# A change to a kernel

A Trainium2 kernel in raw Bass. Each change is traced through the code before it is run; then its result is given, and at the end why.

## The inputs

From the reference program:

~~~python
kernel_name = 'mk_early_fusion_embed_d1_tok_img1024_r4_f2f66d'
~~~

The reference program's inputs, by name, type and shape:

~~~text
x: float32 [32, 3, 96, 96]
x_txt: int32 [32, 77]
L0_tok_ln1_g: float32 [768]
L0_tok_ln1_b: float32 [768]
L0_tok_W_proj: float32 [768, 256]
L0_tok_b_proj: float32 [256]
L0_tok_ln2_g: float32 [256]
L0_tok_ln2_b: float32 [256]
L0_tok_cls_token: float32 [1, 1, 256]
L0_tok_pos_emb: float32 [1, 37, 256]
L0_txt_coeff_weight: float32 [50257, 4]
L0_txt_base_embed_weight: float32 [4, 256]
L0_txt_lang_bias: float32 [4, 256]
L0_attn_wq: float32 [256, 256]
L0_attn_wk: float32 [256, 256]
L0_attn_wv: float32 [256, 256]
L0_attn_wo: float32 [256, 256]
L0_ffn_gw1: float32 [64, 256]
L0_ffn_gb1: float32 [64]
L0_ffn_gw2: float32 [8, 64]
L0_ffn_gb2: float32 [8]
L0_ffn_qWm: float32 [256, 256]
L0_ffn_qU: float32 [8, 256, 16]
L0_ffn_qS: float32 [8, 16]
L0_ffn_qV: float32 [8, 16, 256]
L0_ffn_qb: float32 [256]
L0_ffn_kWm: float32 [256, 256]
L0_ffn_kU: float32 [8, 256, 16]
L0_ffn_kS: float32 [8, 16]
L0_ffn_kV: float32 [8, 16, 256]
L0_ffn_kb: float32 [256]
L0_ffn_vWm: float32 [256, 256]
L0_ffn_vU: float32 [8, 256, 16]
L0_ffn_vS: float32 [8, 16]
L0_ffn_vV: float32 [8, 16, 256]
L0_ffn_vb: float32 [256]
L0_ffn_oWm: float32 [256, 256]
L0_ffn_oU: float32 [8, 256, 16]
L0_ffn_oS: float32 [8, 16]
L0_ffn_oV: float32 [8, 16, 256]
L0_ffn_ob: float32 [256]
~~~

## The kernel

This version passes the check below. Parts that the changes do not touch are left out, as marked.

~~~python
from contextlib import ExitStack
import concourse.bass as bass
from concourse import mybir
F32 = mybir.dt.float32
F32R = mybir.dt.float32r
I32 = mybir.dt.int32
U32 = mybir.dt.uint32
ALU = mybir.AluOpType
ACT = mybir.ActivationFunctionType
AX = mybir.AxisListType
B = 32
D = 256
KC = D // 128
# ... lines 14 to 23 left out
G = 4
GT = G * T
# ... lines 26 to 45 left out
COLS = dict(g1=(0, PCH), b1=(PCH, PCH), bias_q=(12, KC), bias_k=(14, KC), bias_v=(16, KC), svals=(18, 4))
# ... lines 47 to 52 left out
    def __init__(self, sem, per_group=1, unit=1, first=0):
        self.sem, self.per_group, self.unit, self.first = sem, per_group, unit, first
    def wait(self, eng, g, n):
        done = self.per_group * (g - self.first) + n + 1
        if done > 0:
            eng.wait_ge(self.sem, self.unit * done)
class LayerEvent:
    def __init__(self, linear, mixture, per_group):
        self.events = (Event(linear, per_group), Event(mixture, per_group, first=NG))
    def of(self, g):
        return self.events[is_mixture(g)]
    def wait(self, eng, g, n):
        self.of(g).wait(eng, g, n)
def is_mixture(g):
    return g >= NG
def sample(g, s):
    return G * (g % NG) + s
def span(g):
    return slice(G * (g % NG), G * (g % NG) + G)
def blocks_of(g):
    return (0, 1) if g == 0 else (g + 1,)
# ... lines 74 to 80 stand in the diff
        ("WARM", 6),
        ("XT", 0), ("QK", 0, 0), ("QK", 0, 1), ("QK", 0, 2), ("QK", 0, 3), ("V", 0, 0), ("S", 0, 0), ("V", 0, 1),
        ("XT", 1),
        ("AV", 0, 0), ("S", 0, 1), ("QK", 1, 0), ("TN", 0, 0), ("QK", 1, 1), ("TC", 0, 0), ("EP", 3),
        ("AV", 0, 1), ("S", 0, 2), ("QK", 1, 2), ("TN", 0, 1), ("ET", 2), ("OUT", 0, 0), ("QK", 1, 3), ("EX", 2, 0),
        ("TC", 0, 1), ("EX", 2, 1), ("EP", 4),
        ("AV", 0, 2), ("S", 0, 3), ("V", 1, 0), ("TN", 0, 2), ("EX", 3, 0), ("OUT", 0, 1), ("EX", 3, 1), ("TC", 0, 2),
        ("AV", 0, 3), ("S", 1, 0), ("V", 1, 1), ("TN", 0, 3), ("OUT", 0, 2), ("EP", 5), ("XT", 2), ("TC", 0, 3),
    ),
    act=(
        ("SPLIT", 0), ("TE", 0), ("ET", 0), ("EX", 0, 0), ("EX", 0, 1), ("EX", 1, 0), ("EX", 1, 1), ("LNX", 0),
        ("XT", 0), ("QK", 0, 0), ("QK", 0, 1), ("QK", 0, 2), ("QK", 0, 3), ("V", 0, 0), ("LNX", 1), ("V", 0, 1),
        ("XT", 1),
        ("AV", 0, 0), ("QK", 1, 0), ("QK", 1, 1), ("TE", 2), ("TC", 0, 0),
        ("AV", 0, 1), ("QK", 1, 2), ("ET", 2), ("QK", 1, 3), ("EX", 2, 0), ("TC", 0, 1), ("EX", 2, 1),
        ("AV", 0, 2), ("V", 1, 0), ("EX", 3, 0), ("EX", 3, 1), ("TC", 0, 2),
        ("AV", 0, 3), ("LNX", 2), ("V", 1, 1), ("XT", 2), ("TC", 0, 3), ("TE", 4),
    ),
    dve=(
        ("ES", 0), ("BASES", 0), ("ES", 1), ("BIAS", 0), ("EA", 0), ("TS", 0, 0), ("EA", 1), ("EZ", 0), ("EZ", 1),
        ("TS", 0, 1), ("ES", 2), ("LN", 0), ("EA", 2), ("LNX", 0), ("REST", 0), ("EZ", 2), ("XT", 0), ("LN", 1), ("QK", 0, 0),
        ("QK", 0, 1), ("QM", 0, 1), ("QK", 0, 2), ("QK", 0, 3), ("SX", 0, 0), ("XT", 1), ("ES", 3),
        ("SX", 0, 1), ("TN", 0, 0), ("TS", 2, 0), ("QK", 1, 0), ("QK", 1, 1), ("TS", 2, 1), ("EA", 3),
        ("SX", 0, 2), ("TN", 0, 1), ("EZ", 3), ("OUT", 0, 0), ("QK", 1, 2), ("QK", 1, 3), ("ES", 4), ("EA", 4),
        ("SX", 0, 3), ("TN", 0, 2), ("OUT", 0, 1), ("LN", 2), ("EZ", 4),
        ("SX", 1, 0), ("TN", 0, 3), ("OUT", 0, 2), ("ES", 5), ("EA", 5), ("XT", 2), ("LN", 3), ("TS", 4, 0), ("TS", 4, 1),
    ),
    pool=(
        ("GA", 0), ("MASK", 0), ("EW", 0), ("EW", 1), ("EV", 0), ("EV", 1), ("EW", 2), ("LN", 0), ("EV", 2),
        ("GA", 2), ("QM", 0, 0), ("LN", 1), ("EW", 3), ("GA", 4),
        ("QM", 1, 0), ("EV", 3), ("QM", 1, 1), ("EW", 4), ("EV", 4), ("LN", 2), ("EW", 5), ("LN", 3),
        ("EV", 5), ("GA", 6),
    ),
)
LINEAR_ORDER = dict(
    pe=(
        ("S", 0, 1), ("AV", 0, 0), ("QK", 1, 0), ("QK", 1, 1), ("TN", 0, 0), ("OUT", -1, 3),
        ("ET", 3),
        ("S", 0, 2), ("AV", 0, 1), ("TC", 0, 0), ("QK", 1, 2), ("QK", 1, 3), ("TN", 0, 1), ("OUT", 0, 0),
        ("EX", 3, 0),
        ("S", 0, 3), ("AV", 0, 2), ("TC", 0, 1), ("V", 1, 0), ("TN", 0, 2), ("OUT", 0, 1), ("EX", 3, 1), ("XT", 2), ("TC", 0, 2),
        ("S", 1, 0), ("AV", 0, 3), ("V", 1, 1), ("TN", 0, 3), ("OUT", 0, 2), ("EP", 5), ("TC", 0, 3),
    ),
    act=(
        ("AV", 0, 0), ("QK", 1, 0), ("QK", 1, 1), ("ET", 3),
        ("AV", 0, 1), ("TC", 0, 0), ("LNX", 2), ("QK", 1, 2), ("QK", 1, 3), ("EX", 3, 0),
        ("AV", 0, 2), ("TC", 0, 1), ("V", 1, 0), ("EX", 3, 1), ("XT", 2), ("TC", 0, 2),
        ("AV", 0, 3), ("V", 1, 1), ("TE", 4), ("TC", 0, 3),
    ),
    dve=(
        ("SX", 0, 1), ("TN", 0, 0), ("OUT", -1, 3), ("QK", 1, 0), ("QK", 1, 1), ("EZ", 4),
        ("SX", 0, 2), ("TN", 0, 1), ("OUT", 0, 0), ("QK", 1, 2), ("QK", 1, 3), ("ES", 5),
        ("SX", 0, 3), ("TN", 0, 2), ("OUT", 0, 1), ("XT", 2), ("TS", 4, 0),
        ("SX", 1, 0), ("TN", 0, 3), ("OUT", 0, 2), ("LN", 3), ("EA", 5), ("TS", 4, 1),
    ),
    pool=(
        ("QM", 1, 0), ("QM", 1, 1), ("EW", 5), ("LN", 3), ("EV", 5), ("GA", 6),
    ),
# ... lines 139 to 176 stand in the diff
        ("AV", 0, 2), ("S", 0, 3), ("TN", 0, 2), ("V", 1, 0), ("M", 1, 0), ("OM", -1, 2), ("TC", 0, 2), ("MT", 1, 0),
        ("M", 1, 1), ("V", 1, 1),
        ("S", 1, 0), ("AV", 0, 3), ("MT", 1, 1), ("TN", 0, 3), ("M", 1, 2), ("OM", -1, 3), ("TC", 0, 3), ("MT", 1, 2),
        ("M", 1, 3),
    ),
    act=(
        ("AV", 0, 0), ("SX", 0, 1), ("QK", 1, 0), ("QK", 1, 1), ("TC", 0, 0),
        ("AV", 0, 1), ("SX", 0, 2), ("QK", 1, 2), ("QK", 1, 3), ("TC", 0, 1),
        ("AV", 0, 2), ("SX", 0, 3), ("V", 1, 0), ("TC", 0, 2), ("V", 1, 1),
# ... lines 186 to 192 stand in the diff
    ),
    pool=(
        ("QM", 1, 0), ("QM", 1, 1), ("KM", 1, 0), ("KM", 1, 1), ("HB", 1),
    ),
)
LAST_ORDER = dict(
    pe=(
        ("AV", 0, 0), ("OV", -1), ("S", 0, 1), ("MT", 0, 3), ("TN", 0, 0), ("OM", -1, 0), ("TC", 0, 0),
        ("AV", 0, 1), ("S", 0, 2), ("OS", 0, 0), ("TN", 0, 1), ("OM", -1, 1), ("TC", 0, 1), ("OM", 0, 0),
        ("AV", 0, 2), ("S", 0, 3), ("OS", 0, 1), ("TN", 0, 2), ("OM", -1, 2), ("TC", 0, 2), ("OM", 0, 1),
        ("AV", 0, 3), ("OS", 0, 2), ("TN", 0, 3), ("OM", -1, 3), ("TC", 0, 3), ("OM", 0, 2), ("OS", 0, 3),
        ("OM", 0, 3),
    ),
    act=(
        ("AV", 0, 0), ("SX", 0, 1), ("TC", 0, 0),
        ("AV", 0, 1), ("SX", 0, 2), ("TC", 0, 1),
        ("AV", 0, 2), ("SX", 0, 3), ("TC", 0, 2),
        ("AV", 0, 3), ("TC", 0, 3),
    ),
    dve=(
        ("OV", -1), ("MX", 0, 3), ("TN", 0, 0), ("OM", -1, 0), ("TC", 0, 0),
        ("OS", 0, 0), ("TN", 0, 1), ("OM", -1, 1), ("TC", 0, 1), ("OM", 0, 0),
        ("OS", 0, 1), ("TN", 0, 2), ("OM", -1, 2), ("TC", 0, 2), ("OM", 0, 1),
        ("OS", 0, 2), ("TN", 0, 3), ("OM", -1, 3), ("TC", 0, 3), ("OM", 0, 2), ("OS", 0, 3), ("OM", 0, 3),
# ... lines 217 to 224 left out
def steps_of(engine):
    for name, n, *args in FIRST_ORDER[engine]:
        yield 0, name, n, args
    for i in range(1, 2 * NG):
        for name, shift, *args in order_of(i, engine):
# ... lines 230 to 235 left out
            elif g < 2 * NG and name not in (LINEAR_ONLY if is_mixture(g) else MIXTURE_ONLY):
                yield i, name, g, args
USES_RING = dict(OS=1, OM=1, OV=1, XT=KC, QK=1, V=1, MT=1, G=1, XV=1, ET=2, EX=1, EP=1)
OFF_RING = {2: ("S", 0)}
def off_ring(name, g):
    return name == "EP" and g in OFF_RING or name == "OM" and g < LAST - 1
# ... lines 242 to 248 left out
def network(nc, A, k, out):
    with ExitStack() as c:
# ... lines 251 to 279 left out
        x_plain = sb("x_plain", [128, KC, GT])
        w_sel = sb("w_sel", [128, 3, G])
        gown = sb("gown", [G, G, 2, R])
        sb("z_rest", [128, 5 * D - KC * GT - 3 * G - SEL])
# ... lines 284 to 321 left out
        xnT = [sb(f"xnT{p}", [128, KC, GT], F32R) for p in range(2)]
        xnT_low = [sb(f"xnT_low{p}", [128, KC, GT], F32R) for p in range(2)]
        with ExitStack() as first:
            expo = [first.enter_context(nc.sbuf_tensor(f"expo{p}", [128, GT], F32)) for p in range(2)]
            relu = [first.enter_context(nc.sbuf_tensor(f"relu{p}", [128, GT], F32)) for p in range(2)]
        ctx_high = sb("ctx_high", [128, KC, GT], F32R)
        ctx_low = sb("ctx_low", [128, KC, GT], F32R)
        full = [[sb(f"{n}_full{p}", [128, KC, GT]) for p in range(2)] for n in "qk"]
        with ExitStack() as first:
            xin = [first.enter_context(nc.sbuf_tensor(f"xin{n}", [128, XIN], F32)) for n in range(RING)]
        half = [[], [sb(f"k_half{p}", [128, KC, 2, GT]) for p in range(2)]]
        xvs = [sb(f"xvs{n}", [128, GT]) for n in range(3)]
        mwide = [sb(f"mwide{p}", [128, SLOTS, T], F32R) for p in range(2)] + mwide_later
        half[0] += [sb(f"q_half{p}", [128, KC, 2, GT]) for p in range(2)]
# ... lines 336 to 353 left out
        pooled = sb("pooled", [128, KC, G])
# ... lines 355 to 377 left out
        xt_filled, xnT_ready, low_ready = event("xt_filled", KC), event("xnT_ready", KC), event("low_ready", KC)
# ... lines 379 to 384 left out
        tn_filled, den_ready = event("tn_filled", G), event("den_ready", G)
        rden_ready, ctx_ready = event("rden_ready", G), event("ctx_ready", G)
        tc_filled, ctxT_ready = event("tc_filled", G), event("ctxT_ready", G)
        out_filled, res_ready = event("out_filled", G), event("res_ready", G)
        def mixture_event(name, per_group=1, unit=1):
            return event(name, per_group, unit, NG)
        khalf_ready = mixture_event("khalf_ready", KC)
        pool_ready, h1_filled = mixture_event("pool_ready", KC), mixture_event("h1_filled")
        h1_ready, lg_filled = mixture_event("h1_ready"), mixture_event("lg_filled")
        top_ready, gate = mixture_event("top_ready", 2), mixture_event("gate", 10)
        gexp_ready = mixture_event("gexp_ready")
        gt_filled, cT_ready = mixture_event("gt_filled"), mixture_event("cT_ready", 4)
        xv_filled, xvs_ready = mixture_event("xv_filled", 3), mixture_event("xvs_ready", 3)
        ov_filled, xvo_high_ready = mixture_event("ov_filled"), mixture_event("xvo_high_ready")
        xvo_ready = mixture_event("xvo_ready", G)
        ctx_high_ready, ctx_low_ready = mixture_event("ctx_high_ready", KC * G), mixture_event("ctx_low_ready", KC * G)
        m_filled, max_done = mixture_event("m_filled", 2 * G), mixture_event("max_done", 2 * G)
        mt_filled, mwide_ready = mixture_event("mt_filled", G), mixture_event("mwide_ready", G)
# ... lines 403 to 409 stand in the diff
        base_loaded, cls_loaded, idx_loaded = sem("base_loaded"), sem("cls_loaded"), sem("idx_loaded")
        gathered = [sem(f"gathered{p}") for p in range(2)]
        consts, ident_ready = sem("consts"), sem("ident_ready")
        two_ready, wg_ready, wsum_filled, wsum_ready = sem("two_ready"), sem("wg_ready"), sem("wsum_filled"), sem("wsum_ready")
        prep, cls_ready, cls_landed = sem("prep"), sem("cls_ready"), sem("cls_landed")
        p_stats, p_aggr, p_var, prs_ready = event("p_stats", 2), event("p_aggr"), event("p_var", 2), event("prs_ready")
        pos_ready = event("pos_ready")
        ep_filled, yt_ready, y_ready = event("ep_filled"), event("yt_ready"), event("y_ready")
        y_stats, y_aggr, y_var, yrs_ready = event("y_stats"), event("y_aggr"), event("y_var"), event("yrs_ready")
        zn_ready, z_ready = event("zn_ready"), event("z_ready")
        z_landed = [sem(f"z_landed{p}") for p in range(2)]
        ts, te, cp_ready = event("ts", 6), event("te"), event("cp_ready", 2)
        et_filled, coefT_ready = event("et_filled", 2), event("coefT_ready", 2)
        ex_filled, text_ready = event("ex_filled", 2), event("text_ready", 2)
        turns = ring_turns()
        def ring(*use):
            return psA[turns[use]]
        def block_bank(blk):
            if blk in OFF_RING:
                return psS[:, 0]
            return ring("EP", blk, 0)
# ... lines 431 to 434 left out
        def out_bank(g, s):
            return psO if off_ring("OM", g) else ring("OM", g, s, 0)
# ... lines 437 to 440 left out
        def run(engine, part, after=None):
            last = None
            for i, name, g, args in steps_of(engine):
                if after is not None and last is not None and i != last and last in after:
                    after[last]()
                last = i
                part[name](g, *args)
        with nc.Block() as block:
            @block.tensor
            def _(pe):
# ... lines 451 to 456 left out
                def next_a(use, event_, g, n):
                    fill(("A", turns[use]), event_, g, n)
                    return ring(*use)
                def split_products(w, w_at, x, x_at, weights_stay):
                    wh, wl = upper[w][w_at], lower[w][w_at]
                    xh, xl = xnT[x][x_at], xnT_low[x][x_at]
# ... lines 463 to 469 left out
                def XT(g):
                    for kc in range(KC):
                        ps = next_a(("XT", g, kc), pool_ready if is_mixture(g) else low_ready, g, kc)
# ... lines 473 to 478 left out
                def QK(g, n):
                    mix = is_mixture(g)
                    ps = next_a(("QK", g, n, 0), full_ready if mix else qk_relu, g, n)
                    tensor, cc = divmod(n, KC)
                    name = "qk"[tensor]
                    if n == 0:
                        low_ready.wait(pe, g, KC - 1)
# ... lines 486 to 498 left out
                    accumulate(ps[:, 0:GT], *products).then_inc(qk_filled.sem, 1)
                def V(g, n):
                    mix = is_mixture(g)
# ... lines 502 to 526 left out
                def S(g, s):
                    mix = is_mixture(g)
                    for p in range(2):
                        fill(("S", p), probs_ready, g, 2 * s + p)
# ... lines 531 to 541 left out
                def M(g, s):
                    for p in range(2):
                        fill(("S", p), max_done, g, 2 * s + p)
# ... lines 545 to 547 left out
                def MT(g, s):
                    ps = next_a(("MT", g, s, 0), mwide_ready, g, s)
                    mpart.wait(pe, g, 2 * s + 1)
                    nc.tensor.transpose(ps[:, 0:T], mrow[s][:].rearrange("p r w -> p (r w)"), ident[0:T, 0:T]
                                        ).then_inc(mt_filled.sem, 1)
                def G_(g, n):
                    if n == 0:
                        ps = next_a(("G", g, n, 0), h1_ready, g, 0)
                        pool_ready.wait(pe, g, KC - 1)
                        accumulate(ps[0:GH, 0:G], *((gw1T[:, kc], pooled[:, kc]) for kc in range(KC))
                                   ).then_inc(h1_filled.sem, 1)
                    elif n == 1:
                        ps = next_a(("G", g, n, 0), top_ready, g, 1)
                        h1_ready.wait(pe, g, 0)
                        nc.tensor.matmul(ps[0:G, 0:E], h1[:], gw2T[:], start=True, stop=True
                                         ).then_inc(lg_filled.sem, 1)
                    else:
                        ps = next_a(("G", g, n, 0), cT_ready, g, 3)
                        gate.wait(pe, g, 9)
                        nc.tensor.transpose(ps[:, 0:G], gwide[:].rearrange("p e r -> p (e r)"), ident[0:G, 0:G])
                        nc.tensor.transpose(ps[:, G:2 * G], gown[:].rearrange("p s k r -> p (s k r)"), ident[0:G, 0:G]
                                            ).then_inc(gt_filled.sem, 1)
# ... lines 570 to 576 stand in the diff
                            rows = v_sel[:, 2 * s:2 * s + 2].rearrange("p i (r c) -> p (i r) c", r=R)
                            mm = nc.tensor.matmul(ps[2 * R * s:2 * R * (s + 1), 0:T],
                                                  rows[:, :, n * KC + kc], x_plain[:, kc, s * T:(s + 1) * T],
                                                  start=kc == 0, stop=kc == KC - 1, skip_group_check=True)
                    mm.then_inc(xv_filled.sem, 1)
                def AV(g, s):
                    fill("O", avT_ready, g, s)
                    if s % 2 == 0:
                        v_ready.wait(pe, g, s // 2)
                    for p in range(2):
                        probs_ready.wait(pe, g, 2 * s + p)
                        for cc in range(KC):
                            for r in (2 * p, 2 * p + 1):
                                for par in range(2):
                                    h = cc * HALF_HEADS + 2 * r + par
                                    mm = nc.tensor.matmul(
                                        psO[VW * (h % 4):VW * (h % 4 + 1), (h // 4) * T:(h // 4 + 1) * T],
                                        v_ext[g % 2][:, s, h], probs[s % 2][:, r * SLOTS + 2 * cc + par],
                                        start=True, stop=True, skip_group_check=True)
# ... lines 596 to 602 left out
                def TC(g, s):
                    if is_mixture(g):
# ... lines 605 to 616 left out
                def OV(g):
                    ps = next_a(("OV", g, 0), xvo_ready, g, G - 1)
# ... lines 619 to 625 left out
                    accumulate(ps[:, 0:GT], *products).then_inc(ov_filled.sem, 1)
                def OUT(g, s):
# ... lines 628 to 642 left out
                def OM(g, s):
                    if off_ring("OM", g):
                        fill("O", res_ready, g, s)
                    else:
                        next_a(("OM", g, s, 0), summed(g), g, s)
# ... lines 648 to 687 left out
                def EX(g, n):
                    ps = next_a(("EX", g, n, 0), text_ready, g, n)
                    coefT_ready.wait(pe, g // 2, g % 2)
                    if g == 0:
                        pe.wait_ge(prep, 7)
                    for i in range(2):
                        first = (G * (g % 2) + 2 * n + i) * TXT
                        mm = nc.tensor.matmul(ps[0:TXT, i * D:(i + 1) * D], coefT[g // 2 % 2][:, first:first + TXT],
                                              bases[:], start=True, stop=True)
                    mm.then_inc(ex_filled.sem, 1)
                pe.wait_ge(ident_ready, 2)
                pe.wait_ge(w_loaded, 16 * 2)
                pe.wait_ge(two_ready, 2)
                accumulate(psO[0:2, 0:D], *((two[:, kc], wraw[:, kc]) for kc in range(PCH))).then_inc(wsum_filled, 1)
                run("pe", dict(EP=EP, ET=ET, EX=EX, XT=XT, QK=QK, V=V, S=S, M=M, MT=MT, G=G_, XV=XV, AV=AV, TN=TN,
                               TC=TC, OV=OV, OS=OS, OUT=OUT, OM=OM, PICK=PICK, WARM=WARM))
            @block.scalar
            def _(act):
# ... lines 706 to 711 stand in the diff
                    ps = ring("QK", g, n, 0)
                    tensor, cc = divmod(n, KC)
                    qk_filled.wait(act, g, n)
                    if is_mixture(g):
                        nc.scalar.activation(full[tensor][g % 2][:, cc], ps[:, 0:GT], ACT.Identity,
                                             bias=bias_qs[:, cc:cc + 1] if tensor == 0 else col("bias_k", cc),
                                             scale=Q_SCALE if tensor == 0 else 1.0
                                             ).then_inc(full_ready.of(g).sem, 1)
                    else:
                        full_ready.wait(act, g, n - 2)
                        nc.scalar.activation(expo[n % 2][:], ps[:, 0:GT], ACT.Exp)
                        nc.scalar.activation(relu[n % 2][:], ps[:, 0:GT], ACT.Relu).then_inc(qk_relu.sem, 1)
                def V(g, n):
                    v_filled.wait(act, g, n)
                    nc.scalar.activation(
                        v_ext[g % 2][:, 2 * n:2 * n + 2, :, 0:HD],
                        ring("V", g, n, 0)[0:T].rearrange("p (b h d) -> p b h d", b=2, h=HEADS), ACT.Copy
                    ).then_inc(v_ready.sem, 1)
                def SX(g, s):
                    if is_mixture(g):
# ... lines 732 to 735 left out
                def G_(g, n):
                    if n == 0:
                        h1_filled.wait(act, g, 0)
                        nc.scalar.activation(h1[0:GH], ring("G", g, n, 0)[0:GH, 0:G], ACT.Relu,
# ... lines 740 to 743 left out
                def AV(g, s):
                    av_filled.wait(act, g, s)
                    nc.scalar.activation(avT[:].rearrange("p g t -> p (g t)"), psO[:, 0:GT], ACT.Copy
                                         ).then_inc(avT_ready.sem, 1)
                def TC(g, s):
                    tc_filled.wait(act, g, s)
                    if not is_mixture(g):
                        nc.scalar.activation(ctxT[:].rearrange("p c t -> p (c t)"), psN[:, 0:KC * T], ACT.Copy
# ... lines 752 to 765 left out
                def ET(g):
                    for n, (first, last) in enumerate(TURNS):
                        et_filled.wait(act, g // 2, n)
                        nc.scalar.activation(coefT[g // 2 % 2][:, first * 128:last * 128],
                                             ring("ET", g, n)[0:3 * NC, 0:(last - first) * 128], ACT.Copy
                                             ).then_inc(coefT_ready.sem, 1)
                def EX(g, n):
                    ex_filled.wait(act, g, n)
                    at = hid[0:TXT, sample(g, 2 * n):sample(g, 2 * n) + 2]
                    nc.scalar.activation(at.rearrange("p b e -> p (b e)"), ring("EX", g, n, 0)[0:TXT], ACT.Copy
                                         ).then_inc(text_ready.sem, 1)
                def split(layer, names):
                    for n in names:
                        nc.scalar.activation(upper[layer + n][:], plain[layer + n][:], ACT.Copy).then_inc(w_upper, 1)
# ... lines 780 to 792 left out
                def split_o():
                    for n in ("mT_o", "vT_o", "uT_o"):
                        nc.scalar.activation(upper[n][:], plain[n][:], ACT.Copy).then_inc(o_upper, 1)
                act.wait_ge(cols_loaded, 16)
                for n, name in enumerate(("g1", "b1")):
                    nc.scalar.activation(two[:, :, n], col(name), ACT.Copy).then_inc(two_ready, 1)
                nc.scalar.mul(bias_qs[:], col("bias_q"), Q_SCALE).then_inc(init_act, 1)
                act.wait_ge(w_loaded, 16 * 2)
                for kc in range(1, PCH, 2):
                    nc.scalar.activation(wg[:, kc], wraw[:, kc], ACT.Copy, scale=col("g1", kc)).then_inc(wg_ready, 1)
                act.wait_ge(wsum_filled, 1)
                nc.scalar.activation(gb_rows[:], psO[0:2, 0:D], ACT.Copy).then_inc(wsum_ready, 1)
                act.wait_ge(wsum_filled, 3)
                nc.scalar.activation(wsum[:], psN[:, 0:D], ACT.Copy).then_inc(wsum_ready, 1)
                act.wait_ge(init_act, 1)
                run("act", dict(XT=XT, QK=QK, V=V, SX=SX, G=G_, AV=AV, TC=TC, LNX=LNX, TE=TE, ET=ET, EX=EX,
# ... lines 809 to 811 left out
            def _(dve):
                def LN(g):
                    if not is_mixture(g):
# ... lines 815 to 826 left out
                    nc.vector.tensor_scalar(ve[:], mv[:, :, 1], LN_EPS, None, ALU.add).then_inc(ln_var.sem, 1)
                    nc.vector.tensor_scalar(mneg[:], mv[:, :, 0], -1.0, None, ALU.mult).then_inc(ln_var.sem, 1)
                def QK(g, n):
                    if not is_mixture(g):
                        tensor, cc = divmod(n, KC)
                        qk_relu.wait(dve, g, n)
                        nc.vector.scalar_tensor_tensor(full[tensor][g % 2][:, cc], expo[n % 2][:], 1.0, relu[n % 2][:],
                                                       ALU.min, ALU.add).then_inc(full_ready.of(g).sem, 1)
                def SX(g, s):
                    if not is_mixture(g):
# ... lines 837 to 842 left out
                def M(g, s):
                    for p in range(2):
                        m_filled.wait(dve, g, 2 * s + p)
                        nc.vector.tensor_reduce(mtop[s][:, 2 * p:2 * p + 2], pair(p), AX.X, ALU.max
                                                ).then_inc(max_done.sem, 1)
                    max_done.wait(dve, g, 2 * s + 1)
                    high = mrow[s][:, :, 0:SLOTS]
                    nc.vector.tensor_copy(high.bitcast(F32R), mtop[s][:]).then_inc(mpart.sem, 1)
                    mpart.wait(dve, g, 2 * s)
                    nc.vector.tensor_tensor(mrow[s][:, :, SLOTS:2 * SLOTS], mtop[s][:], high, ALU.subtract
                                            ).then_inc(mpart.sem, 1)
                def MX(g, s):
                    mt_filled.wait(dve, g, s)
                    nc.vector.tensor_tensor(
                        mwide[s][:], ring("MT", g, s, 0)[:, 0:T].unsqueeze(1).broadcast_to([128, SLOTS, T]),
                        minus_slot[:].unsqueeze(2).broadcast_to([128, SLOTS, T]), ALU.mult
                    ).then_inc(mwide_ready.sem, 1)
                def XT(g):
                    for kc in range(KC):
                        ps = ring("XT", g, kc)
                        xnT_ready.wait(dve, g, kc)
                        nc.vector.tensor_tensor(xnT_low[g % 2][:, kc], ps[:, 0:GT], xnT[g % 2][:, kc].bitcast(F32),
                                                ALU.subtract).then_inc(low_ready.sem, 1)
                        if is_mixture(g):
                            nc.vector.tensor_reduce(pooled[:, kc], ps[:, 0:GT].rearrange("p (s t) -> p s t", s=G),
                                                    AX.X, ALU.add).then_inc(pool_ready.sem, 1)
                def G_(g, n):
                    ps = ring("G", g, n, 0)
                    if n == 1:
                        lg_filled.wait(dve, g, 0)
                        nc.vector.max(top[:], ps[0:G, 0:E]).then_inc(top_ready.sem, 1)
                        top_ready.wait(dve, g, 0)
                        u_selected.wait(dve, g - 1, 2 * G - 1)
                        nc.vector.max_index(topi[:], top[:], ps[0:G, 0:E]).then_inc(top_ready.sem, 1)
                    else:
                        gt_filled.wait(dve, g, 0)
                        nc.vector.tensor_scalar(cT[:, 3, span(g)], ps[:, 0:G], col("svals", 3), None,
                                                ALU.mult).then_inc(cT_ready.sem, 1)
                        u_selected.wait(dve, g, 2 * G - 1)
                        xvs_ready.wait(dve, g - 1, 2)
                        for i in range(3):
                            nc.vector.tensor_scalar(w_sel[:, i], ps[:, G:2 * G], u_sel[g % 2][:, 3 * D + i:3 * D + i + 1],
                                                    None, ALU.mult).then_inc(cT_ready.sem, 1)
                def XV(g, n):
                    xv_filled.wait(dve, g, n)
                    if n == 0:
                        cT_ready.wait(dve, g, 3)
                    nc.vector.tensor_tensor(
                        xvs[n][:].rearrange("p (b t) -> p b t", b=G),
                        ring("XV", g, n, 0)[:, 0:T].unsqueeze(1).broadcast_to([128, G, T]),
                        w_sel[:, n].unsqueeze(2).broadcast_to([128, G, T]), ALU.mult
                    ).then_inc(xvs_ready.sem, 1)
                def TN(g, s):
# ... lines 896 to 898 left out
                    if not is_mixture(g):
                        nc.vector.tensor_scalar(den[:], sums, DEN_EPS, None, ALU.add).then_inc(den_ready.sem, 1)
# ... lines 901 to 906 left out
                def TC(g, s):
                    if is_mixture(g):
                        cols = slice(s * T, (s + 1) * T)
                        ctx_high_ready.wait(dve, g, KC * s + KC - 1)
                        for kc in range(KC):
                            nc.vector.scalar_tensor_tensor(
                                ctx_low[:, kc, cols], psN[:, kc * T:(kc + 1) * T], col("bias_v", kc),
                                ctx_high[:, kc, cols].bitcast(F32), ALU.add, ALU.subtract).then_inc(ctx_low_ready.sem, 1)
                def OV(g):
                    ps = ring("OV", g, 0)
                    ov_filled.wait(dve, g, 0)
                    nc.vector.tensor_tensor(
                        xvo_high[:, 0:GT].rearrange("p (b t) -> p b t", b=G),
                        ps[:, 0:GT].rearrange("p (b t) -> p b t", b=G),
# ... lines 921 to 928 left out
                def OUT(g, s):
                    add_output(g, s, psO)
                def add_output(g, s, bank):
                    hb = hid[:, sample(g, s)]
                    produced(g).wait(dve, g, s)
                    nc.vector.tensor_tensor(hb, bank[0:T, 0:D], hb, ALU.add).then_inc(summed(g).sem, 1)
                def OM(g, s):
# ... lines 936 to 938 left out
                def OS(g, s):
                    ps = ring("OS", g, s, 0)
# ... lines 941 to 952 left out
                def TS(g, n):
# ... lines 954 to 956 left out
                    if n == 0:
                        dve.wait_ge(gathered[q % 2], 16 * GATHERS * (q // 2 + 1))
                        nc.vector.tensor_reduce(cmax[:], at, AX.X, ALU.max).then_inc(ts.sem, 1)
# ... lines 960 to 964 left out
                    nc.vector.tensor_reduce(csum[:], at, AX.X, ALU.add).then_inc(ts.sem, 1)
# ... lines 966 to 978 left out
                def ES(blk):
# ... lines 980 to 988 left out
                    nc.vector.tensor_scalar(pve[:, blk:blk + 1], pmv[:, blk, 1:2], LN_EPS, None, ALU.add
# ... lines 990 to 992 left out
                def EA(blk):
# ... lines 994 to 998 left out
                    nc.vector.scalar_tensor_tensor(yt[:], wsum[:], pneg[:, blk:blk + 1],
                                                   block_bank(blk)[:, 0:D], ALU.mult, ALU.add
# ... lines 1001 to 1005 left out
                    nc.vector.scalar_tensor_tensor(zb[:], yt[:], prs[:, blk:blk + 1], ybias[:], ALU.mult, ALU.add
# ... lines 1007 to 1012 left out
                    nc.vector.tensor_scalar(yve[:, blk:blk + 1], ymv[:, blk, 1:2], LN_EPS, None, ALU.add
                                            ).then_inc(y_var.sem, 1)
                def EZ(blk):
# ... lines 1016 to 1021 left out
                    nc.vector.scalar_tensor_tensor(zb[:], zb[:], yrs[:, blk:blk + 1],
                                                   xin[blk % RING][:, 2 * PD:XIN], ALU.mult, ALU.add
                                                   ).then_inc(z_ready.sem, 1)
                def BASES(_):
# ... lines 1026 to 1029 left out
                    nc.vector.tensor_tensor(b15[:], braw[:, 0], braw[:, 1], ALU.add).then_inc(prep, 1)
# ... lines 1031 to 1033 left out
                    nc.vector.tensor_tensor(cls[:, 0], cls[:, 0], cls[:, 1], ALU.add).then_inc(cls_ready, 1)
# ... lines 1035 to 1037 left out
                    nc.vector.scalar_tensor_tensor(bases[:], b15_high[:].bitcast(F32), blow[:, 0:1], b15[:], ALU.mult, ALU.add
                                                   ).then_inc(prep, 1)
                def BIAS(_):
                    dve.wait_ge(rows_loaded, 16)
                    dve.wait_ge(wsum_filled, 3)
                    nc.vector.tensor_tensor(ybias[:], psO[:, 0:D], row("bproj"), ALU.add).then_inc(wsum_ready, 1)
                def QM(g, cc):
# ... lines 1045 to 1049 left out
                def LNX(g):
                    ln_rstd.wait(dve, g, 1)
                    for s in range(G // 2, G):
                        nc.vector.tensor_scalar(xn[:, s], hid[:, sample(g, s)], rstd[:, s:s + 1], shiftn[:, s:s + 1],
                                                ALU.mult, ALU.add).then_inc(xn_ready.sem, 1)
# ... lines 1055 to 1069 left out
                nc.vector.tensor_reduce(
                    parity[:], ident[:].rearrange("p (r a d) -> p a r d", r=ROW_TILES, a=2), AX.XY, ALU.add
                ).then_inc(init_dve, 1)
                nc.vector.tensor_reduce(
                    minus_slot[:], ident[:].rearrange("p (r w) -> p w r", r=ROW_TILES)[:, 0:2 * SLOTS].rearrange(
                        "p (c w) r -> p w r c", c=2), AX.XY, ALU.add).then_inc(init_dve, 1)
                nc.vector.tensor_reduce(
                    bscale[:], ident[0:3 * NC, 0:3 * NC].rearrange("p (a n) -> p a n", a=3)[:, :, 0:NB], AX.XY, ALU.add
                ).then_inc(prep, 1)
                nc.vector.tensor_reduce(blow[:], ident[0:3 * NC, 2 * NC:3 * NC], AX.X, ALU.add).then_inc(prep, 1)
# ... lines 1080 to 1088 left out
                run("dve", dict(LN=LN, QK=QK, SX=SX, M=M, MX=MX, XT=XT, G=G_, XV=XV, TN=TN, TC=TC, OV=OV, OS=OS, OUT=OUT, OM=OM, TS=TS,
                                ES=ES, EA=EA, EZ=EZ, BASES=BASES, BIAS=BIAS, REST=REST, QM=QM, LNX=LNX),
                    {5: clear_rows})
            @block.gpsimd
            def _(pool):
                def LN(g):
# ... lines 1095 to 1105 left out
                def QM(g, cc):
                    halves(g, 0, cc, qhalf_ready)
                def KM(g, cc):
                    halves(g, 1, cc, khalf_ready)
                def G_(g, n):
                    def chained(e, ins):
                        ins.then_inc(gate.sem, 1)
                        gate.wait(pool, g, e)
                    top_ready.wait(pool, g, 1)
                    chained(0, nc.gpsimd.tensor_copy(topf[:], topi[:, 0:2]))
                    chained(1, nc.gpsimd.tensor_tensor(gdiff[:], top[:, 1:2], top[:, 0:1], ALU.subtract))
                    gexp_ready.wait(pool, g, 0)
                    chained(2, nc.gpsimd.tensor_scalar(gden[:], gexp[:], 1.0, None, ALU.add))
                    chained(3, nc.gpsimd.tensor_tensor(gval[:, 0:1], gden[:], minus1[:], ALU.pow))
                    chained(4, nc.gpsimd.tensor_tensor(gval[:, 1:2], gexp[:], gval[:, 0:1], ALU.mult))
                    for i in range(2):
                        chained(5 + i, nc.gpsimd.tensor_scalar(
                            gsel[:, i], iotaf[:], topf[:, i:i + 1], gval[:, i:i + 1], ALU.is_equal, ALU.mult))
                    chained(7, nc.gpsimd.tensor_tensor(gates[:], gsel[:, 0], gsel[:, 1], ALU.add))
                    chained(8, nc.gpsimd.tensor_copy(gwide[:], gates[:].unsqueeze(2).broadcast_to([G, E, R])))
# ... lines 1126 to 1136 stand in the diff
                    nc.gpsimd.tensor_tensor(hg, hg, row("ob")[0:T].unsqueeze(1).broadcast_to([T, G, D]), ALU.add
                                            ).then_inc(hob_ready.sem, 1)
                def GA(g):
                    q = g // 2
                    if q == 0:
                        pool.wait_ge(idx_loaded, 16)
                    for n in range(GATHERS):
                        nc.gpsimd.indirect_dma_start(
                            gath[:, q, n], None, A["coeff"],
                            bass.IndirectOffsetOnAxis(ap=idx[:, q, n:n + 1], axis=0)).then_inc(gathered[q % 2], 16)
                def EW(blk):
                    p_var.wait(pool, blk, 0)
                    nc.gpsimd.tensor_tensor(prs[:, blk:blk + 1], pve[:, blk:blk + 1], nhalf[:, 0:1], ALU.pow
                                            ).then_inc(prs_ready.sem, 1)
                    pos = xin[blk % RING][:, 2 * PD:XIN]
                    pool.wait_ge(rows_loaded, 16)
                    pool.wait_ge(x_loaded[blk % RING], 16 * (blk // RING + 1))
                    nc.gpsimd.tensor_tensor(pos, pos, row("b2"), ALU.add).then_inc(pos_ready.sem, 1)
                def EV(blk):
# ... lines 1156 to 1173 left out
                def later_constants():
                    nc.gpsimd.memset(h1[:], 1.0).then_inc(init_pool, 1)
                    nc.gpsimd.memset(minus1[:], -1.0).then_inc(init_pool, 1)
                    nc.gpsimd.iota(iota[:], pattern=[[1, E]], base=0, channel_multiplier=0).then_inc(init_pool, 1)
                    pool.wait_ge(init_pool, 3)
                    nc.gpsimd.tensor_copy(iotaf[:], iota[:]).then_inc(init_pool, 1)
                    pool.wait_ge(init_pool, 4)
                def rests_o():
                    for n, name in enumerate(("mT_o", "vT_o", "uT_o")):
                        pool.wait_ge(o_upper, n + 1)
                        nc.gpsimd.tensor_tensor(lower[name][:], plain[name][:], upper[name][:].bitcast(F32), ALU.subtract
                                                ).then_inc(o_lower, 1)
                def rests_mT():
                    for n, w in enumerate("qkv"):
                        weight_rest(3 + n, "mT_" + w)
                pool.dma_start(idx[:], A["idx"]).then_inc(idx_loaded, 16)
                nc.gpsimd.memset(ident[:], 0.0).then_inc(consts, 1)
                pool.wait_ge(consts, 1)
                nc.gpsimd.affine_select(out=ident[:], in_=ident[:], compare_op=ALU.not_equal, fill=1.0, base=0,
# ... lines 1193 to 1199 stand in the diff
                def load_block(blk):
                    sp.dma_start(xin[blk % RING][:], A["xin"][blk]).then_inc(x_loaded[blk % RING], 16)
                def place_block(blk):
                    z_ready.wait(sp, blk, 0)
                    first = TXT + 1
                    to = hid[first + MAIN:T] if blk == 0 else hid[first:first + MAIN, span(blk - 1)]
                    sp.dma_start(to.rearrange("t b e -> t (b e)"), z[blk % 2][:]).then_inc(z_landed[blk % 2], 16)
                def store(rows, bs):
                    to = out[bs, IMG:T] if rows.start < TXT else out[bs, rows.start - TXT:rows.stop - TXT]
                    sp.dma_start(to.rearrange("b t d -> t b d"), hid[rows, bs]).then_inc(stored, 16)
                sp.dma_start(cols[:], A["cols"]).then_inc(cols_loaded, 16)
                for n in range(2):
                    part = slice(n * PCH // 2, (n + 1) * PCH // 2)
                    sp.dma_start(wraw[:, part], A["w_proj"][:, part]).then_inc(w_loaded, 16)
                load_block(0)
                for n in range(2):
                    sp.dma_start(cls[:, n], A["cls"][n].partition_broadcast(B)).then_inc(cls_loaded, 16)
                sp.dma_start(braw[:], A["bases"]).then_inc(base_loaded, 16)
# ... lines 1218 to 1251 left out
                def select(g):
                    top_ready.wait(sp, g, 1)
                    xv_filled.wait(sp, g - 1, 2)
# ... lines 1255 to 1278 left out
def program(nc, A, out):
    with ExitStack() as c:
        k = dict(plain={}, upper={}, lower={})
# ... lines 1282 to 1290 left out
        shapes = dict(mT=[128, KC, D], vT=[128, KC, ER])
# ... lines 1292 to 1320 left out
def kernel(**inputs):
# ... lines 1322 to 1338 left out
    laid["cols"] = np.concatenate(
        [given[n].reshape(-1, 128).T for n in ("tok_ln1_g", "tok_ln1_b", "ffn_qb", "ffn_kb", "ffn_vb")]
        + [given[f"ffn_{n}S"].reshape(ER, 1) for n in PROJ], axis=1)
# ... lines 1342 to 1357 left out
    laid["u_sel"] = np.concatenate([given[f"ffn_{n}U"].transpose(0, 2, 1) for n in "qkv"]
                                   + [given[f"ffn_{n}S"][:, :, None] for n in "qkv"], axis=2)
# ... lines 1360 to 1370 left out
~~~

## The check

Each version is built for the chip and then run in the instruction-level simulator with its race detector on. The run must end, and the outputs must be finite and agree with the reference within bounds. A version can fail by a data race, a semaphore race, a deadlock, NaN or inf, wrong values, a read of memory that it has not written, or a refusal by the build. The simulator fills memory that was never written with NaN and refuses most reads of bytes that still belong to an earlier tile. The race detector takes semaphore waits and drains, with what follows from them, as order. Queue order serves between TensorE's matmuls and transposes, except in the row-tile case below; on another engine it does not order a compute instruction's write after an earlier compute instruction's read, whatever the distance. It also counts as data races, when nothing orders them, two engines on one PSUM bank and 32-partition quadrant, reads included; two matmuls from different row tiles of one tiling mode into one bank and quadrant; and two Pool instructions in which different Q7 cores both read or both write the same 16 partitions, the cores being counted from each operand's start partition. A wait on an engine's compute instruction covers its earlier compute instructions. Most reads of SBUF or PSUM bytes last written under another tensor's name are refused, padding included.

## Change 1, to the kernel above

~~~diff
--- before.py
+++ after.py
@@ -74,7 +74,7 @@
 PAIRED = ("GA", "TS", "TE", "ET")
 BY_BLOCK = ("EP", "ES", "EA", "EZ", "EW", "EV")
 LINEAR_ONLY = ("ET", "EX", "TS", "TE", "GA", "OUT")
-MIXTURE_ONLY = ("HB", "XP", "G", "XV", "M", "MT", "MX", "KM", "OV", "OM")
+MIXTURE_ONLY = ("HB", "G", "XV", "M", "MT", "MX", "KM", "OV", "OM")
 FIRST_ORDER = dict(
     pe=(
         ("EP", 0), ("PICK", 0), ("EP", 1), ("EP", 2), ("ET", 0), ("EX", 0, 0), ("EX", 0, 1), ("EX", 1, 0), ("EX", 1, 1),
@@ -139,38 +139,38 @@
 )
 MIXTURE_ORDER = dict(
     pe=(
-        ("AV", 0, 0), ("S", 0, 1), ("OV", -1), ("QK", 1, 0), ("TN", 0, 0), ("OUT", -1, 3), ("M", 0, 2),
+        ("AV", 0, 0), ("S", 0, 1), ("XV", 1, 2), ("OV", -1), ("QK", 1, 0), ("TN", 0, 0), ("OUT", -1, 3), ("M", 0, 2),
         ("OM", -1, 0), ("QK", 1, 1), ("MT", 0, 2), ("TC", 0, 0), ("XT", 2),
-        ("AV", 0, 1), ("S", 0, 2), ("G", 2, 0), ("QK", 1, 2), ("TN", 0, 1), ("G", 2, 1), ("OUT", 0, 0), ("M", 0, 3),
+        ("AV", 0, 1), ("S", 0, 2), ("QK", 1, 2), ("G", 2, 0), ("TN", 0, 1), ("G", 2, 1), ("OUT", 0, 0), ("M", 0, 3),
         ("OM", -1, 1), ("QK", 1, 3), ("MT", 0, 3), ("TC", 0, 1),
         ("AV", 0, 2), ("S", 0, 3), ("V", 1, 0), ("TN", 0, 2), ("OUT", 0, 1), ("M", 1, 0),
         ("OM", -1, 2), ("V", 1, 1), ("MT", 1, 0), ("TC", 0, 2),
-        ("G", 2, 2), ("AV", 0, 3), ("S", 1, 0), ("XV", 2, 0), ("XV", 2, 1), ("TN", 0, 3), ("OUT", 0, 2), ("M", 1, 1),
-        ("OM", -1, 3), ("XV", 2, 2), ("TC", 0, 3), ("MT", 1, 1),
+        ("AV", 0, 3), ("G", 2, 2), ("S", 1, 0), ("XV", 2, 0), ("TN", 0, 3), ("OUT", 0, 2), ("M", 1, 1), ("XV", 2, 1),
+        ("OM", -1, 3), ("TC", 0, 3), ("MT", 1, 1),
     ),
     act=(
         ("AV", 0, 0), ("SX", 0, 1), ("QK", 1, 0), ("LNX", 2), ("QK", 1, 1), ("TC", 0, 0), ("XT", 2),
-        ("AV", 0, 1), ("SX", 0, 2), ("G", 2, 0), ("QK", 1, 2), ("QK", 1, 3), ("TC", 0, 1),
+        ("AV", 0, 1), ("SX", 0, 2), ("QK", 1, 2), ("G", 2, 0), ("QK", 1, 3), ("TC", 0, 1),
         ("AV", 0, 2), ("SX", 0, 3), ("V", 1, 0), ("G", 2, 1), ("V", 1, 1), ("TC", 0, 2),
         ("AV", 0, 3), ("SX", 1, 0), ("TC", 0, 3),
     ),
     dve=(
-        ("SX", 0, 1), ("OV", -1), ("TN", 0, 0), ("OUT", -1, 3), ("M", 0, 2), ("QK", 1, 0), ("OM", -1, 0),
+        ("SX", 0, 1), ("XV", 1, 2), ("OV", -1), ("TN", 0, 0), ("OUT", -1, 3), ("M", 0, 2), ("QK", 1, 0), ("OM", -1, 0),
         ("QK", 1, 1), ("MX", 0, 2), ("TC", 0, 0), ("XT", 2),
         ("SX", 0, 2), ("TN", 0, 1), ("G", 2, 1), ("OUT", 0, 0), ("M", 0, 3), ("QK", 1, 2), ("OM", -1, 1), ("QK", 1, 3),
         ("MX", 0, 3), ("TC", 0, 1),
         ("SX", 0, 3), ("TN", 0, 2), ("OUT", 0, 1), ("M", 1, 0), ("OM", -1, 2), ("MX", 1, 0),
-        ("TC", 0, 2), ("LN", 3),
-        ("G", 2, 2), ("SX", 1, 0), ("XV", 2, 0), ("TN", 0, 3), ("XV", 2, 1), ("OUT", 0, 2), ("M", 1, 1), ("OM", -1, 3),
-        ("MX", 1, 1), ("TC", 0, 3), ("XV", 2, 2),
+        ("TC", 0, 2), ("G", 2, 2), ("LN", 3),
+        ("SX", 1, 0), ("XV", 2, 0), ("TN", 0, 3), ("OUT", 0, 2), ("M", 1, 1), ("OM", -1, 3),
+        ("MX", 1, 1), ("XV", 2, 1), ("TC", 0, 3),
     ),
     pool=(
-        ("QM", 1, 0), ("QM", 1, 1), ("KM", 1, 0), ("XP", 2), ("KM", 1, 1), ("G", 2, 1), ("LN", 3), ("HB", 1),
+        ("QM", 1, 0), ("QM", 1, 1), ("KM", 1, 0), ("KM", 1, 1), ("G", 2, 1), ("LN", 3), ("HB", 1),
     ),
 )
 BEFORE_LAST_ORDER = dict(
     pe=(
-        ("AV", 0, 0), ("S", 0, 1), ("OV", -1), ("QK", 1, 0), ("TN", 0, 0), ("M", 0, 2), ("OM", -1, 0), ("QK", 1, 1),
+        ("AV", 0, 0), ("S", 0, 1), ("XV", 1, 2), ("OV", -1), ("QK", 1, 0), ("TN", 0, 0), ("M", 0, 2), ("OM", -1, 0), ("QK", 1, 1),
         ("MT", 0, 2), ("TC", 0, 0),
         ("AV", 0, 1), ("S", 0, 2), ("QK", 1, 2), ("TN", 0, 1), ("M", 0, 3), ("OM", -1, 1), ("QK", 1, 3), ("MT", 0, 3),
         ("TC", 0, 1),
@@ -186,7 +186,7 @@
         ("SX", 1, 0), ("AV", 0, 3), ("TC", 0, 3),
     ),
     dve=(
-        ("OV", -1), ("TN", 0, 0), ("M", 0, 2), ("OM", -1, 0), ("MX", 0, 2), ("TC", 0, 0),
+        ("XV", 1, 2), ("OV", -1), ("TN", 0, 0), ("M", 0, 2), ("OM", -1, 0), ("MX", 0, 2), ("TC", 0, 0),
         ("TN", 0, 1), ("M", 0, 3), ("OM", -1, 1), ("MX", 0, 3), ("TC", 0, 1),
         ("TN", 0, 2), ("M", 1, 0), ("OM", -1, 2), ("TC", 0, 2), ("MX", 1, 0), ("M", 1, 1),
         ("MX", 1, 1), ("TN", 0, 3), ("M", 1, 2), ("OM", -1, 3), ("TC", 0, 3), ("MX", 1, 2), ("M", 1, 3),
@@ -403,7 +403,7 @@
         hob_ready, stored = mixture_event("hob_ready"), sem("stored")
         mpart = mixture_event("mpart", 2 * G)
         v_selected, u_selected = mixture_event("v_selected", 2 * G, 16), mixture_event("u_selected", 2 * G, 16)
-        x_ready = mixture_event("x_ready")
+        x_ready = mixture_event("x_ready", KC)
         w_loaded, cols_loaded, rows_loaded = sem("w_loaded"), sem("cols_loaded"), sem("rows_loaded")
         x_loaded, wo_loaded = [sem(f"x_loaded{n}") for n in range(RING)], sem("wo_loaded")
         lin_loaded, mix_loaded, rest_loaded = sem("lin_loaded"), sem("mix_loaded"), sem("rest_loaded")
@@ -570,7 +570,7 @@
                 def XV(g, n):
                     ps = next_a(("XV", g, n, 0), xvs_ready, g, n)
                     if n == 0:
-                        x_ready.wait(pe, g, 0)
+                        x_ready.wait(pe, g, KC - 1)
                         v_selected.wait(pe, g, 2 * G - 1)
                     for kc in range(KC):
                         for s in range(G):
@@ -706,6 +706,10 @@
                 def XT(g):
                     for kc in range(KC):
                         xt_filled.wait(act, g, kc)
+                        if is_mixture(g):
+                            xv_filled.wait(act, g - 1, 2)
+                            nc.scalar.activation(x_plain[:, kc], ring("XT", g, kc)[:, 0:GT], ACT.Copy
+                                                 ).then_inc(x_ready.sem, 1)
                         nc.scalar.activation(xnT[g % 2][:, kc], ring("XT", g, kc)[:, 0:GT], ACT.Copy
                                              ).then_inc(xnT_ready.sem, 1)
                 def QK(g, n):
@@ -1126,11 +1130,6 @@
                     chained(9, nc.gpsimd.tensor_tensor(
                         gown[:], gval[:].unsqueeze(1).unsqueeze(3).broadcast_to([G, G, 2, R]),
                         ident[0:G, 0:G].unsqueeze(2).unsqueeze(3).broadcast_to([G, G, 2, R]), ALU.mult))
-                def XP(g):
-                    low_ready.wait(pool, g, KC - 1)
-                    xv_filled.wait(pool, g - 1, 2)
-                    nc.gpsimd.tensor_tensor(x_plain[:], xnT[g % 2][:].bitcast(F32), xnT_low[g % 2][:].bitcast(F32), ALU.add
-                                            ).then_inc(x_ready.sem, 1)
                 def HB(g):
                     hg = hid[:, span(g)]
                     xn_ready.wait(pool, g, G - 1)
@@ -1193,7 +1192,7 @@
                                         pattern=[[-1, 128]], channel_multiplier=1).then_inc(ident_ready, 2)
                 nc.gpsimd.memset(nhalf[:], -0.5).then_inc(consts, 2)
                 pool.wait_ge(consts, 3)
-                run("pool", dict(XP=XP, LN=LN, QM=QM, KM=KM, G=G_, HB=HB, GA=GA, EW=EW, EV=EV,
+                run("pool", dict(LN=LN, QM=QM, KM=KM, G=G_, HB=HB, GA=GA, EW=EW, EV=EV,
                                  MASK=MASK), {0: later_constants, 3: rests_mT, 7: rests_o})
             @block.sync
             def _(sp):
~~~

### Trace

**Step 1. Hunks in diff order.**
- `MIXTURE_ONLY` drops `"XP"`.
- `MIXTURE_ORDER`: `("XV", 2, 2)` becomes `("XV", 1, 2)` at the head of the next iteration on pe and dve. `G` 0 moves behind `QK` 2 on pe and act, `G` 2 moves on pe and dve, `XV` 1 moves, and pool loses `XP`.
- `BEFORE_LAST_ORDER` gains `("XV", 1, 2)` on pe and dve.
- `x_ready` gets per_group `KC` = 2.
- PE `XV` waits `x_ready` with n = `KC - 1`.
- ACT `XT` gains a wait on `xv_filled` and a copy from the XT ring bank to `x_plain[:, kc]`.
- Pool `XP` and its dict entry go.

**Step 2. Does every XV still run exactly once, on both engines?** `order_of` is left out. The names used at shift 2 imply that `MIXTURE_ORDER` serves i = 6 to 13, `BEFORE_LAST_ORDER` 14 and `LAST_ORDER` 15. At i = 6, `("XV", 1, 2)` names g = 7, which `MIXTURE_ONLY` filters, while XV(8,0) and XV(8,1) run. At i = 7, XV(8,2) runs, then XV(9,0) and XV(9,1). At i = 13, XV(14,2), XV(15,0) and XV(15,1) run. At i = 14, XV(15,2) runs. Each group gets 0, 1, 2 in order, so the counts of `xv_filled` and `xvs_ready` stay 3 per group.

**Step 3. x_ready counts.** ACT increments twice per mixture group. PE waits for 2*(g-8)+2, so 2 for g = 8 and 16 for g = 15. Only `XV` with n = 0 waits, and n = 1, 2 follow it on PE. This is right.

**Step 4. Can ACT overwrite x_plain while PE reads it?** `xv_filled.wait(act, g - 1, 2)` gives 3*(7-8)+3 = 0 for g = 8, hence no wait, and no earlier XV exists. For g = 9 it waits for 3, the completion of XV(8,2), the last reader. For g = 15 it waits for 21. No read is left uncovered.

**Step 5. Does that wait form a cycle?** At i = 7, PE runs AV, S, XV(8,2) and later XT(9). XV(8,2) comes ahead of the XT that ACT must serve, and its operands come from iteration 6. PE does not need ACT's XT(9) before XV(8,2). At i = 13, XV(14,2) likewise precedes XT(15). The order of steps answers the question.

**Step 6. PSUM: is the XT bank read by two engines at once?** ACT now reads it twice, and `xnT_ready` is incremented by the second copy. DVE does `xnT_ready.wait(dve, g, kc)` before its subtract; that wait covers ACT's earlier copy too. PE refills the bank on `pool_ready`, incremented by DVE after those reads. The PSUM page of the Trainium skill lets ScalarE read PSUM and counts read against read as a collision, so this wait is the one that matters, and it holds.

**Step 7. Legality and value.** Source and destination are [128, GT] fp32, PSUM to SBUF. The old value was rounded xnT plus its remainder; the new one is the bank itself. PE reads `x_plain` as plain fp32 as before. Both kc halves are written under the name `x_plain` before XV(8,0).

**Step 8. x_plain sits in a region closed by `z_rest`, which suggests reuse of older bytes.** The earlier owners are in left-out lines. Formerly Pool wrote after `low_ready` from DVE. Now ACT XT(8) follows PE's XT(8). At i = 6 PE has TC(6,0) before XT(8), and the event `ctx_ready` from DVE's TN(6,0) feeds that TC, so DVE's text work and `clear_rows` after iteration 5 lie earlier. The text blocks end near i = 3, and their `z` must have landed in `hid` for the normalisations that precede. The printed lines show no open old access, though the chain is partly unseen.

**Step 9. Single-buffered v_sel, w_sel, xvs.** `select(g)` still waits `xv_filled` (g-1, 2), now met at the head of the iteration, while its wait `top_ready` (g, 1) comes later. DVE `G_` n = 2 waits `xvs_ready` (g-1, 2), and XV(g-1,2) is at the head of DVE's same iteration. `xvs[2]` is written after `xv_filled` of PE's XV(g,2), which follows V(g-1,1) from the previous iteration. V(g,0), the first likely user of `xvs[2]`, is later on PE than XV(g,2). Nothing reads too early.

**Step 10. Ring trip, middle iteration.** The size of `psA` is left out; taking 4 banks, the PE uses are XV2, OV, QK0, QK1, MT2, XT, XT, QK2, G0, G1, QK3, MT3, V0, V1, MT(1,0), G2, XV0, XV1, MT(1,1). MT2 waits for XV2's consumer, G0 for MX(0,2), G1 for XT, G2 for MX(0,3), XV0 for V0, MT(1,1) for MX(1,0), and the next XV2 for G2's `cT_ready`. Each of these DVE or ACT steps precedes the point where its engine would need the blocked PE step. A larger ring only relaxes this, and `ring_turns()` recomputes the turns.

**Step 11. Cross-engine order at the moved G and XV.** ACT runs QK2, G0, QK3, and PE issues QK2, G0, TN, G1, then QK3. DVE G(2,1) waits for PE G1, which waits for ACT's h1; ACT is free to reach it. DVE G(2,2) stands after TC(0,2) and waits for PE G2, issued after AV(0,3). AV(0,3) needs SX(0,3) and the release of psO by OUT(0,1) or OM(-1,2), all earlier on DVE. Pool's gate chain needs ACT G(2,1), after V0, which PE issues before AV(0,3). DVE MX(1,1) stands before XV(2,1): PE reaches MT(1,1) after XV1, OM and TC(0,3), none of which needs DVE's XV(2,1) or TC(0,3). No cycle closes.

At i = 6 the linear QK2 on ACT needs `full_ready` of n = 0, done by DVE before XT; QK3 needs n = 1, likewise done. At i = 14, XV(15,2) leads DVE, and PE reaches it after AV and S served by ACT.

**Step 12. Removed XP: what order went with it?** It gave Pool `low_ready`. Pool's later G waits `top_ready`, which DVE increments after XT, so LN(3) and HB on Pool remain behind XT. KM(1,1) between them depends on QK3, itself later on PE than XT. Its reads of xnT and xnT_low vanish, removing hazards only.

**Step 13. Weighing.** No fault was found. The riskiest access is ACT's write of `x_plain` against PE's late XV(g-1,2), closed by `xv_filled.wait(act, g - 1, 2)`; second is the extra bank read, closed by `xnT_ready`. The remaining doubt lies in hidden waits and aliases. The forecast is a pass.

Verdict before the run: it passes the check (chance of passing: 87 in 100).

### Result

The version passed the check. It also gave the right result on a Trainium2 chip.

## Why change 1 passed

A near version failed with a data race:

~~~text
PsumBankConflict: PSUM bank conflict (core 0): DVE READ(psA0) and the earlier Activation READ(psA0) both use PSUM bank 4, partitions 0-31, and nothing orders them: the earlier instruction is Activation instruction #219 and engine DVE is only synchronized with Activation instructions through #217.
Prior Instruction I-5779 : ACT Activation out=[dt.float32@x_plain_set:[[912, 128], [1, 456]]] in=[dt.float32@psA0_set:[[512, 128], [1, 456]], 0, 1, 0] func=ActivationFunctionType.Copy  update:S[x_ready]++1
[cut]
~~~

From that version to this one:

~~~diff
--- before.py
+++ after.py
@@ -707,10 +707,10 @@
                     for kc in range(KC):
                         xt_filled.wait(act, g, kc)
+                        if is_mixture(g):
+                            xv_filled.wait(act, g - 1, 2)
+                            nc.scalar.activation(x_plain[:, kc], ring("XT", g, kc)[:, 0:GT], ACT.Copy
+                                                 ).then_inc(x_ready.sem, 1)
                         nc.scalar.activation(xnT[g % 2][:, kc], ring("XT", g, kc)[:, 0:GT], ACT.Copy
                                              ).then_inc(xnT_ready.sem, 1)
-                    for kc in range(KC if is_mixture(g) else 0):
-                        xv_filled.wait(act, g - 1, 2)
-                        nc.scalar.activation(x_plain[:, kc], ring("XT", g, kc)[:, 0:GT], ACT.Copy
-                                             ).then_inc(x_ready.sem, 1)
                 def QK(g, n):
                     ps = ring("QK", g, n, 0)
@@ -868,9 +868,7 @@
                         nc.vector.tensor_tensor(xnT_low[g % 2][:, kc], ps[:, 0:GT], xnT[g % 2][:, kc].bitcast(F32),
                                                 ALU.subtract).then_inc(low_ready.sem, 1)
-                    for kc in range(KC if is_mixture(g) else 0):
-                        x_ready.wait(dve, g, kc)
-                        nc.vector.tensor_reduce(
-                            pooled[:, kc], ring("XT", g, kc)[:, 0:GT].rearrange("p (s t) -> p s t", s=G),
-                            AX.X, ALU.add).then_inc(pool_ready.sem, 1)
+                        if is_mixture(g):
+                            nc.vector.tensor_reduce(pooled[:, kc], ps[:, 0:GT].rearrange("p (s t) -> p s t", s=G),
+                                                    AX.X, ALU.add).then_inc(pool_ready.sem, 1)
                 def G_(g, n):
                     ps = ring("G", g, n, 0)
~~~

The place most exposed is the XT bank, because ACT now reads it twice and DVE reads it as well. In this version ACT issues the `x_plain[:, kc]` copy first and the `xnT` copy second, and only the second carries `xnT_ready`. DVE's `xnT_ready.wait(dve, g, kc)` therefore covers both ACT reads before the subtract and the `pooled` reduce touch the bank.

The near version copied to `x_plain` in a later loop, after both `xnT_ready` increments. The message shows that ACT read of psA0, updating `x_ready`, as Activation #219, while DVE is synchronized only through #217. The DVE instruction is cut off; likely it is the subtract, whose only printed wait is `xnT_ready`. The old reduce did wait `x_ready`.

The deciding rule is that two engines must not access one PSUM bank and quadrant unordered, reads included. The check enforces it, and the PSUM page says the same of the chip, where such reads, when they coincide, raise an error and mostly return wrong data. The check adds that a wait on an engine's compute instruction covers its earlier compute instructions.

Overwriting `x_plain` is closed separately: `xv_filled.wait(act, g - 1, 2)` asks for 0 at g = 8, 3 at g = 9 and 21 at g = 15. PE's `x_ready.wait(pe, g, KC - 1)` asks for 2 up to 16.

The trace in hindsight. Step 6 decided it: the wait on the second ACT copy also covers the first. Step 13 ranked that bank read only second, behind the `x_plain` write.

Step 11 is false where it puts "SX(0,3) and the release of psO" as "all earlier on DVE": in a middle mixture trip SX runs on ACT, since DVE's `SX` acts only `if not is_mixture(g)`. ACT issues SX(0,3) without needing DVE's G(2,2), so the no-cycle finding stands.

Step 2 rested on the left-out `order_of`, step 8 on unseen aliases, step 9 on a "likely user" of `xvs[2]`, and step 10 on an assumed 4 banks. The pass settles that none of these breaks the check. Step 8 also misnames its blocks: `place_block` puts `z` in rows from `TXT + 1` on, while the text rows `hid[0:TXT]` come from `EX`; its conclusion does not depend on the name.

To carry over. When a second engine read of a PSUM bank is added beside an existing one, check that what the other engine waits for covers the last of those reads, not only an earlier one.
